# A change to a kernel

A Trainium2 kernel in raw Bass for eight cores. Each change is traced through the code before it is run; then its result is given, and at the end why.

## The inputs

From the reference program:

~~~python
kernel_name = 'mk_adj_preln_d1_adj_r2_325dd4'
~~~

The reference program's inputs, by name, type and shape, before any split over the cores:

~~~text
x: float32 [128, 120, 512]
adj: float32 [120, 120]
L0_gnn_W1: float32 [512, 128]
L0_gnn_b1: float32 [128]
L0_gnn_W2: float32 [128, 512]
L0_gnn_b2: float32 [512]
L0_gnn_g_w: float32 [128, 120]
L0_gnn_g_b: float32 [128]
L0_gnn_th_w: float32 [128, 120]
L0_gnn_th_b: float32 [128]
L0_gnn_ph_w: float32 [128, 120]
L0_gnn_ph_b: float32 [128]
L0_gnn_wo_w: float32 [120, 128]
L0_gnn_wo_b: float32 [120]
L0_gnn_bn_gamma: float32 [120]
L0_gnn_bn_beta: float32 [120]
L0_gnn_bn_mean: float32 [120]
L0_gnn_bn_var: float32 [120]
~~~

## The kernel

This version passes the check below. Parts that the changes do not touch are left out, as marked.

~~~python
import itertools
from contextlib import ExitStack
import numpy as np
import concourse.bass as bass
from concourse import mybir
from concourse.alu_op_type import AluOpType as ALU
F32, F32R = mybir.dt.float32, mybir.dt.float32r
ACT = mybir.ActivationFunctionType
AX = mybir.AxisListType.X
# ... lines 10 to 15 stand in the diff
STEPS = N - 2
FACTORS = 7
LEAF = 15
LEAF_AT = LEAF + 1
SWEEP_AT = LEAF_AT + 24
SLOTS = 12
SCHEDULE = (("D Lk", "X2", "S", "rS A1", "", "dp Lmax", "", "c", "cL", "e2", "t3 rE", "dlt"),
            ("", "", "", "", "den", "", "", "rden", "ns", "o", "nf o2", "thr rc2"))
LATE = ("D", "Lk", "X2")
LATE_FROM = 76
SWEEPS = 48
TRIED_FIRST, TRIED, TRIED_LAST = 10, 16, 8
TRIED_MOST = max(TRIED_FIRST, TRIED, TRIED_LAST)
REFINE, LEAF_REFINE = (1, 3), 2
RUN = 15
RUNS = N // RUN
EPS = 2.0 ** -24
LN_EPS = 1e-5
BN_EPS = 1e-5
def shape_constants():
    p = np.arange(P)[:, None]
    n = np.arange(N)[None, :]
    parts = {
        "ident": p == np.arange(P)[None, :],
        "ones": np.ones((P, P)),
# ... lines 41 to 54 left out
class Chain:
    def __init__(self, engine, sem):
        self.engine, self.sem, self.n = engine, sem, 0
# ... lines 58 to 60 left out
    def wait(self, back=0):
        if self.n > back:
            self.engine.wait_ge(self.sem, self.n - back)
    def link(self, ins):
        self.mark(ins)
        self.wait()
# ... lines 67 to 70 left out
def gnn_block(nc, x, adj, W1, b1, W2, b2, g_w, g_b, th_w, th_b, ph_w, ph_b, wo_w, wo_b,
              bn_gamma, bn_beta, bn_mean, bn_var, consts, out):
    _, at = shape_constants()
    with ExitStack() as ctx:
# ... lines 75 to 78 left out
        def sem(name):
            return ctx.enter_context(nc.semaphore(name))
        bank = [ctx.enter_context(nc.psum_tensor(f"bank{i}", [P, 512], F32)) for i in range(8)]
# ... lines 82 to 84 left out
        ident, ones, above = (const(k) for k in ("ident", "ones", "above"))
        last, index, row_no, frac, spread, tiny = (
            const(k) for k in ("last", "index", "row", "frac", "spread", "tiny"))
        w1_sb = sb("w1_sb", P, DC, HID)
        w2_sb = sb("w2_sb", P, D)
        b2_row = sb("b2_row", 1, D)
        b2_all = sb("b2_all", P, D)
        b1_col = sb("b1_col", P, 1)
        gwb = sb("gwb", P, N1)
        thb = sb("thb", P, N1)
        phb = sb("phb", P, N1)
        wo_sb = sb("wo_sb", P, HID)
        bn = sb("bn", P, 8)
        bnw = sb("bnw", P, 8)
        woS = sb("woS", P, HID)
# ... lines 100 to 102 left out
        id1 = sb("id1", P, N1)
# ... lines 104 to 109 left out
        F = sb("F", P, 3 * (STEPS + 2) + 1)
# ... lines 111 to 167 left out
        PP = sb("PP", P, RUN + 1, 2 * RUNS)
        rP = sb("rP", P, RUN + 1, 2 * RUNS)
# ... lines 170 to 183 left out
        Y = sb("Y", P, BATCH * HID)
        yb = sb("yb", P, 2, HID)
# ... lines 186 to 194 left out
        w2H = sbr("w2H", P, D)
        w2L = sbr("w2L", P, D)
        fw = sb("fw", P, 3, HID)
        fwH = sbr("fwH", P, 3, HID)
        fwL = sbr("fwL", P, 3, HID)
# ... lines 200 to 216 left out
        s_setv = sem("setup_on_dve")
        s_ls = sem("leaf_sign_ready")
        s_bn = sem("batch_norm_ready")
# ... lines 220 to 232 left out
        s_colp = sem("column_half_updated")
        s_col = sem("column_updated")
        s_pg = sem("p_ready")
        s_qg = sem("q_ready")
        s_row = sem("update_rows")
        s_xrow = sem("update_x_rows")
        s_rx = sem("x_rows_copied")
        s_Aq = sem("matrix_half_updated")
        s_A = sem("matrix_updated")
        s_end = sem("first_entry")
        s_T = sem("tridiagonal_row_ready_and_spread")
        s_V = sem("reflectors_ready")
        s_G = sem("reflector_dots")
        s_L = sem("reflector_factor_ready")
        s_pw = sem("power_product")
        s_pc = sem("power_copied")
        s_Q = sem("transform_ready")
        s_lw = sem("leaf_square_ready")
        s_ln = sem("leaf_normalised_and_squared")
        s_lr = sem("leaf_root_ready")
        s_leaf = sem("leaf_step")
        s_lm = sem("leaf_entry_before_last_ready")
        s_ld = sem("leaf_entries_multiplied")
        s_dp = sem("leaf_mean_ready")
# ... lines 257 to 262 stand in the diff
        s_lp = sem("sweeps_joined_on_dve")
        s_lq = sem("sweeps_joined_on_pe")
        s_tb = sem("leaf_results_turned_and_spread")
        s_lam = sem("largest_eigenvalue_spread")
        s_ind = sem("shifts_compared")
        s_cs = sem("shifts_counted")
        s_xl = [sem("x_loaded_0"), sem("x_loaded_1")]
        s_ysum = sem("row_sum_ready")
        s_ymean = sem("row_mean_ready")
        s_yrelu = sem("relu_ready")
        s_ysq = sem("square_sum_ready")
        s_yrstd = sem("rstd_ready")
        s_ytr = sem("relu_transposed")
        s_yev = sem("relu_transpose_copied")
        s_ymm = sem("first_product")
        s_pool = sem("pool_step")
        s_act = sem("act_step")
        s_fold = sem("folded_weights_ready")
        s_fp = sem("weights_turned_and_copied")
        s_ur = sem("vectors_turned_and_multiplied")
        s_hmm = sem("h_product")
        s_h = sem("h_ready")
        s_yb = sem("first_product_fetched")
        s_omm = sem("out_product")
# ... lines 287 to 321 left out
        def _(sp):
            sp.dma_start(A0[0:N, :], adj).then_inc(s_adj, 16)
            sp.dma_start(C[:, :], consts).then_inc(s_adj, 16)
            for i, v in enumerate((bn_gamma, bn_beta, bn_mean, bn_var, wo_b)):
                sp.dma_start(bn[0:N, i:i + 1], column(v, N)).then_inc(s_w, 16)
            sp.dma_start(b1_col[:, :], column(b1, HID)).then_inc(s_w, 16)
            for t, w, b in ((gwb, g_w, g_b), (thb, th_w, th_b), (phb, ph_w, ph_b)):
                sp.dma_start(t[:, 0:N], w).then_inc(s_w, 16)
                sp.dma_start(t[:, N:N1], column(b, HID)).then_inc(s_w, 16)
            sp.dma_start(wo_sb[0:N, :], wo_w).then_inc(s_w, 16)
            sp.dma_start(w1_sb[:, :, :], W1.rearrange("(c p) h -> p c h", p=P)).then_inc(s_w, 16)
            sp.dma_start(w2_sb[:, :], W2).then_inc(s_w, 16)
            sp.dma_start(b2_row[:, :], b2.rearrange("(o d) -> o d", o=1)).then_inc(s_w, 16)
# ... lines 335 to 343 left out
            for b in range(2, BATCH):
# ... lines 345 to 354 left out
            for b in range(2, BATCH):
                store(b - 2, b % 2)
                load_res(b, b % 2, True)
            for par in range(2):
                store(BATCH - 2 + par, par)
            for par in range(2):
                sp.wait_ge(s_st[par], 16 * (BATCH // 2))
        @block.vector
        def _(dve):
# ... lines 364 to 382 left out
            ch.mark(dve.tensor_copy(unit, ident[0:N, 0:N - 1][:, ::-1]))
            ch.mark(dve.tensor_reduce(col[0:N, 0:1], A, AX, ALU.add))
            ch.link(TT(L1[0:N, :], A, ident[0:N, 0:N], ALU.mult))
            ch.link(dve.tensor_reduce(col[0:N, 1:2], L1[0:N, :], AX, ALU.add))
            ch.link(TT(col[0:N, 2:3], col[0:N, 0:1], col[0:N, 1:2], ALU.subtract))
# ... lines 388 to 390 left out
            TS(L2[0:N, :], ident[0:N, 0:N], col[0:N, 7:8], None, ALU.mult).then_inc(s_setv, 1)
            ch.link(STT(out=L1[0:N, :], in0=ident[0:N, 0:N], scalar=col[0:N, 3:4], in1=A,
# ... lines 393 to 398 left out
            ch.link(TT(LQ[0:N, 0:N], bank[1][0:N, 0:N], LQ[0:N, 0:N], ALU.add))
            A1 = LQ[0:N, 0:N]
            ch.link(STT(out=A1, in0=A1, scalar=0.5, in1=ident[0:N, 0:N], op0=ALU.mult, op1=ALU.subtract))
# ... lines 402 to 604 left out
                ch.mark(STT(out=Q, in0=Q, scalar=-1e25, in1=pick, op0=ALU.max, op1=ALU.mult))
                yield
                ch.mark(STT(out=B, in0=B, scalar=-1e25, in1=pick, op0=ALU.max, op1=ALU.mult))
                yield
                ch.wait(back=1)
                ch.mark(dve.tensor_reduce(dn, Q, AX, ALU.add))
                yield
                ch.wait(back=1)
                ch.mark(dve.tensor_reduce(up, B, AX, ALU.add))
                yield
                ch.mark(TS(al, a, lam, None, ALU.subtract))
                yield
                ch.wait(back=1)
                ch.mark(dve.reciprocal(ev[:, 4, 0:n - 1], dn[:, 0:n - 1]))
                yield
                ch.mark(dve.reciprocal(ev[:, 3, 1:n], up[:, 1:n]))
                yield
            def runs_begin():
                ch.mark(dve.tensor_copy(NE[:, 0, :], nE2[:, 0:N]))
                ch.mark(dve.tensor_copy(NE[:, 1, 1:N], nE2[:, 1:N][:, ::-1]))
                ch.mark(dve.memset(NE[:, 1, 0:1], 0.0))
                ch.mark(dve.memset(ZZ[:, 0:2, :, :], 0.0))
                ch.mark(dve.memset(RR[:, :, 0:1], 1.0))
# ... lines 628 to 634 stand in the diff
                    return t.rearrange("p g (b i) -> p (g b) i", i=RUN)[:, :, i].unsqueeze(2).broadcast_to([P, 2 * RUNS, 2])
                ch.mark(TT(zs_[:, 0, :, :], ZZ[:, 0, :, :], at_(NE, 0), ALU.mult))
                for i in range(RUN):
                    if i == 0:
                        ch.wait(back=1)
                    else:
                        ch.wait()
                    ch.mark(TT(zt[:, :, :], ZZ[:, i + 1, :, :], at_(DD, i), ALU.mult))
                    if i + 1 < RUN:
                        ch.mark(TT(zs_[:, (i + 1) % 2, :, :], ZZ[:, i + 1, :, :], at_(NE, i + 1), ALU.mult))
                    ch.wait(back=1 if i + 1 < RUN else 0)
                    ch.mark(TT(ZZ[:, i + 2, :, :], zt[:, :, :], zs_[:, i % 2, :, :], ALU.add))
                ch.wait()
                ends = ZZ[:, RUN:RUN + 2, :, :].rearrange("p i (g b) v -> p i g b v", g=2)
                ch.mark(dve.reciprocal(rr[:, :], ends[:, 0, :, 0, 0]))
                ch.wait()
                ch.mark(STT(out=RR[:, :, 1], in0=rr[:, :], scalar=1e30, in1=ends[:, 1, :, 0, 0], op0=ALU.min, op1=ALU.mult))
                ch.wait()
                for b in range(1, RUNS - 1):
                    ch.mark(TT(ry[:, 0, :, :], ends[:, :, :, b, 0], RR[:, :, b].unsqueeze(1).broadcast_to([P, 2, 2]), ALU.mult))
                    ch.wait()
                    ch.mark(TT(ry[:, 1, :, :], ry[:, 0, :, :], ends[:, :, :, b, 1], ALU.add))
                    ch.wait()
                    ch.mark(dve.reciprocal(rr[:, :], ry[:, 1, 0, :]))
                    ch.wait()
                    ch.mark(STT(out=RR[:, :, b + 1], in0=rr[:, :], scalar=1e30, in1=ry[:, 1, 1, :], op0=ALU.min, op1=ALU.mult))
                    ch.wait()
# ... lines 662 to 668 stand in the diff
                def run_view(v):
                    return v.rearrange("p (b i) -> p b i", i=RUN)
                up, dn, ru, rd = (ev[:, i, 0:N] for i in range(1, 5))
                for g, q, r in ((0, dn, rd), (1, up[:, ::-1], ru[:, ::-1])):
                    ch.mark(STT(out=run_view(q), in0=side(rP, g, 0), scalar=1e25, in1=side(PP, g, 1), op0=ALU.min, op1=ALU.mult))
                    ch.mark(STT(out=run_view(r), in0=side(rP, g, 1), scalar=1e25, in1=side(PP, g, 0), op0=ALU.min, op1=ALU.mult))
            def twisted(ch, n, e, an, refine, al, ends_too):
                _, up, dn, ru, rd, z = (ev[:, i, 0:n] for i in range(6))
                ch.wait()
                gam, oh2 = ev[:, 6, 0:n], ev[:, 7, 0:n]
                cum = ev[:, 6, 1:n + 1]
                gs, yt, yb, Pd, Pu = (XB[:, i, 0:n] for i in range(5))
                FD, FU = XB[:, 5, 1:n + 1], XB[:, 6, 0:n]
                if ends_too:
                    ch.mark(dve.reciprocal(rd[:, n - 1:n], dn[:, n - 1:n]))
                    yield
                    ch.mark(dve.reciprocal(ru[:, 0:1], up[:, 0:1]))
                    yield
                ch.mark(TT(gam, dn, up, ALU.add))
                yield
                ch.wait()
                ch.mark(TT(gs, gam, al, ALU.subtract))
                yield
# ... lines 692 to 896 left out
            def begin_part(k, i):
                if (k, i) >= held[0] and next(begin, None) == "turn":
                    turns.append(k if i < 2 else k + 1)
                    held[0] = turns[-1], SLOTS - 3
# ... lines 901 to 969 left out
                did("S", dve.tensor_reduce(S, L0, AX, ALU.add))
            lc = Chain(dve, s_leaf)
            begin, held = leaf_begin(), [(LEAF_AT, SLOTS // 2)]
# ... lines 973 to 1051 left out
            ch.link(TT(TR[0:1, 1:1 + STEPS], TR[0:1, 1:1 + STEPS], xy[0:1, :], ALU.mult))
# ... lines 1053 to 1056 left out
            TT(V[0:N, :], ident[0:N, 1:N - 1][:, ::-1], V[0:N, :], ALU.subtract).then_inc(s_V, 1)
            dve.wait_ge(s_T, 2)
            ch.link(dve.tensor_copy(T[:, :], bank[3][:, 0:2 * N + 1]))
            VV = bank[2][0:STEPS, 0:STEPS]
            dve.wait_ge(s_G, 1)
            ch.link(TT(VL[0:STEPS, :], VV, ident[0:STEPS, 0:STEPS], ALU.mult))
            ch.link(dve.tensor_reduce(dg[0:STEPS, 0:1], VL[0:STEPS, :], AX, ALU.add))
            ch.link(dve.reciprocal(dg[0:STEPS, 1:2], dg[0:STEPS, 0:1]))
            ch.link(TS(dg[0:STEPS, 2:3], dg[0:STEPS, 1:2], -2.0, None, ALU.mult))
# ... lines 1066 to 1082 left out
            def leaf_signs():
# ... lines 1084 to 1298 left out
                lc.wait()
                lc.mark(TS(fac, fac, -1.0, None, ALU.add))
                yield
                lc.wait()
                lc.mark(TS(fac, fac, nz, 1.0, ALU.mult, ALU.add))
                yield
                lc.wait()
                dve.tensor_tensor(lf[:, 500:501], sgnS, fac, ALU.mult).then_inc(s_ls, 1)
                yield
            beside = itertools.chain(late_sweeps(), leaf_signs())
            for _ in bisect(ch, 2, N, a, e, an, bank[2][:, 0:1]):
                next(beside, None)
            for _ in beside:
                pass
            runs_begin()
            is_low, is_high, centre, quarter, reach_, step_, middle, move, below_ = (bi[:, i:i + 1] for i in range(14, 23))
            ch.mark(TT(is_high, is_high, is_low, ALU.subtract))
            ch.mark(TS(quarter, w, 0.25, None, ALU.mult))
            ch.mark(STT(out=centre, in0=w, scalar=0.5, in1=lo, op0=ALU.mult, op1=ALU.add))
            ch.wait(back=2)
            ch.mark(TS(is_low, is_high, 0.5, None, ALU.mult))
            ch.wait()
            ch.mark(STT(out=lam, in0=is_low, scalar=w, in1=centre, op0=ALU.mult, op1=ALU.add))
            ch.mark(TT(is_high, is_high, is_high, ALU.mult))
# ... lines 1323 to 1329 stand in the diff
            ch.wait()
            ch.mark(TS(negative, ev[:, 2, 0:N], 0.0, None, ALU.is_lt))
            ch.mark(TT(reach_, reach_, reach_, ALU.mult))
            ch.wait(back=1)
            ch.link(dve.tensor_reduce(below_, negative, AX, ALU.add))
            ch.link(TS(below_, below_, row_no, None, ALU.is_le))
            ch.link(TS(below_, below_, -2.0, 1.0, ALU.mult, ALU.add))
            ch.mark(STT(out=middle, in0=below_, scalar=step_, in1=centre, op0=ALU.mult, op1=ALU.add))
            for _ in twisted(ch, N, e, an, REFINE[0], DD[:, 0, :], False):
                pass
            ch.link(TT(move, lam, middle, ALU.subtract))
# ... lines 1341 to 1347 stand in the diff
            dve.wait_ge(s_setv, 5)
            dve.wait_ge(s_ls, 2)
            in_half = {}
            def done(name, ins):
                ch.mark(ins)
                in_half[name] = ch.n
            def need(*names):
                dve.wait_ge(s_v, max(in_half[name] for name in names))
            ch.wait()
            done("gaps", TS(dAB, dAB, lam, None, ALU.subtract))
            done("masses", dve.tensor_reduce(sgn[:, 0:8], al.rearrange("p (c i) -> p c i", i=LEAF), AX, ALU.add))
            done("ends_A", TT(zAB[:, 0, :], ec[:, 0:7, LEAF - 1], zc[:, 0:7, LEAF - 2], ALU.mult))
            need("gaps")
            done("rgaps", dve.reciprocal(dAB, dAB))
            done("ends_B", TT(zAB[:, 1, :], eN[:, 1:8, 0], zc[:, 1:8, 1], ALU.mult))
            need("masses")
            done("mass", dve.tensor_tensor_scan(sgn[:, 8:16], sgn[:, 0:8], sgn[:, 0:8], 0.0, ALU.add, ALU.bypass))
            done("turned", TT(cz, cz, zc[:, 1:8, 0], ALU.mult))
            need("rgaps", "ends_B")
            done("ends", TT(zAB, zAB, dAB, ALU.mult))
            need("mass")
            done("inA", TS(ia[:, 0, :], sgn[:, 8:15], half, None, ALU.is_gt))
            need("turned")
# ... lines 1371 to 1419 left out
            TS(dgs[0:N, :], ident[0:N, 0:N], t0[0:N], None, ALU.mult).then_inc(s_setv, 1)
            dve.wait_ge(s_ur, 4)
            STT(out=uiT[0:N, :], in0=bank[2][0:N, 0:N], scalar=t0[0:N], in1=ident[0:N, 0:N], op0=ALU.mult,
# ... lines 1423 to 1426 left out
            ch.mark(dve.tensor_copy(fw[0:N1, 2, 0:N], bank[5][0:N1, 0:N]))
            ch.mark(dve.tensor_copy(woU[:, :], bank[5][:, 128:128 + N]))
            ch.wait(back=1)
            ch.mark(upper(fwH[0:N1, 2, 0:N], fw[0:N1, 2, 0:N]))
            ch.wait()
            lower(fwL[0:N1, 2, 0:N], fw[0:N1, 2, 0:N], fwH[0:N1, 2, 0:N]).then_inc(s_fold, 1)
            def keep_out(b, par):
# ... lines 1434 to 1436 left out
                TT(outA[0:N, :], bank[1][0:N, :], b2_all[0:N, :], ALU.add).then_inc(s_o, 1)
# ... lines 1438 to 1440 left out
                upper(outH[0:N1, par, :], outA[0:N1, :]).then_inc(s_oh, 1)
# ... lines 1442 to 1444 left out
            def lower_psi_g(b, par):
                dve.wait_ge(s_ps, b + 1)
                lower(psiL[0:N1, par, :], bank[2][0:N1, 0:HALF], psiH[0:N1, par, :]).then_inc(s_psl, 1)
# ... lines 1448 to 1497 left out
            for b in range(1, BATCH - 1):
                turn(b, b % 2)
            turn(BATCH - 1, 1, more=False)
            sums(BATCH - 1, 1)
            lower_probs(BATCH - 1, 1)
            residual(BATCH - 1, 1)
        @block.scalar
        def _(act):
            RX = bank[6], bank[1]
            def p_term(k):
# ... lines 1508 to 1511 left out
                act.activation(RPS[0:n, k % 2, 0:n], bank[0][0:n, 0:n], ACT.Copy,
                               scale=F[0:n, 3 * k + 3:3 * k + 4]).then_inc(s_rx, 1)
            def x_term(k):
# ... lines 1515 to 1517 left out
                act.activation(RXS[0:n, k % 2, 0:n], RX[k % 2][0:n, 0:n], ACT.Copy,
                               scale=qg[0:n, k:k + 1]).then_inc(s_rx, 1)
# ... lines 1520 to 1522 left out
            def leaf_normal(s):
                act.wait_ge(s_leaf, rS_done[s])
                act.activation(lf[:, 48:48 + LEAF], REC[:, s + 1, 16:16 + LEAF], ACT.Copy, scale=rS).then_inc(s_ln, 1)
                act.wait_ge(s_dp, s + 1)
                act.activation(lf[:, 96:96 + LEAF], REC[:, s, 0:LEAF], ACT.Square, scale=-1.0,
                               bias=dp).then_inc(s_ln, 1)
            def leaf_sign(s):
                act.wait_ge(s_leaf, t3_done[s])
                act.activation(sd, t3, ACT.Sign, bias=tiny[0:1])
            def leaf_root(s):
                act.wait_ge(s_lw, s + 1)
                act.activation(root, dlt, ACT.Sqrt, scale=dlt, bias=e2).then_inc(s_lr, 1)
            def leaf_entries(s):
                act.wait_ge(s_lb, 2 * s + 1)
                act.activation(d_m, dlt, ACT.Identity, scale=2.0, bias=d_l).then_inc(s_lm, 1)
                act.wait_ge(s_lm, s + 1)
                act.activation(dd, d_m, ACT.Abs, scale=d_l).then_inc(s_ld, 1)
            for k in range(STEPS):
                act.wait_ge(s_dx, k + 1)
                act.activation(sq[0:N - 1 - k, k:k + 1], bank[3][0:N - 1 - k, 3:4], ACT.Sqrt,
                               scale=4.0).then_inc(s_sq, 1)
# ... lines 1544 to 1560 left out
            act.activation(VT[0:STEPS, :], bank[6][0:STEPS, 0:N][:, ::-1], ACT.Copy)
            act.activation(WT[0:STEPS, :], bank[6][0:STEPS, 0:N], ACT.Copy).then_inc(s_pc, 1)
            act.wait_ge(s_pw, 2)
            act.activation(PT[0:STEPS, 0, :], bank[2][0:STEPS, 128:128 + STEPS], ACT.Copy).then_inc(s_pc, 1)
            for j in range(FACTORS):
                act.wait_ge(s_pw, j + 3)
                if j < FACTORS - 1:
                    act.activation(WT[0:STEPS, :], bank[6][0:STEPS, 0:N], ACT.Copy)
                    act.activation(PW[0:STEPS, 1 - j % 2, :], bank[2][0:STEPS, 0:STEPS], ACT.Copy)
                    act.activation(PT[0:STEPS, 1 - j % 2, :], bank[2][0:STEPS, 128:128 + STEPS],
                                   ACT.Copy).then_inc(s_pc, 1)
                else:
                    act.activation(WT[0:STEPS, :], bank[6][0:STEPS, 0:N][:, ::-1], ACT.Copy,
                                   scale=dg[0:STEPS, 2:3]).then_inc(s_pc, 1)
            act.wait_ge(s_pw, FACTORS + 3)
            act.activation(QT[0:N, :], bank[5][0:N, 0:N], ACT.Copy).then_inc(s_Q, 1)
# ... lines 1577 to 1581 left out
            def row_sum(b, par):
# ... lines 1583 to 1585 left out
                act.activation(scr[0:N, :], xin[0:N, par, :], ACT.Copy,
                               accum_out=st[0:N, par, 0:1]).then_inc(s_ysum, 1)
            def relu_squares(b, par):
# ... lines 1589 to 1591 left out
                act.activation(rl[0:N, par, :], xin[0:N, par, :], ACT.Relu,
                               bias=st[0:N, par, 1:2]).then_inc(s_yrelu, 1)
                act.wait_ge(s_ysum, b + 1)
                if b >= 2:
                    act.wait_ge(s_pool, b + POOL0 - 1)
                act.activation(scr[0:N, :], xin[0:N, par, :], ACT.Square, bias=st[0:N, par, 1:2],
                               accum_out=st[0:N, par, 2:3]).then_inc(s_ysq, 1)
            def keep_relu_t(b, par):
                act.wait_ge(s_ytr, b + 1)
                if b >= 2:
                    act.wait_ge(s_ymm, b - 1)
                act.activation(rlT[:, par, :, :], bank[7][:, 0:DC * N].rearrange("p (c n) -> p c n", c=DC),
                               ACT.Copy).then_inc(s_yev, 1)
            def keep_first(b, par):
                act.wait_ge(s_ymm, b + 1)
                act.wait_ge(s_yrstd, b + 1)
                act.activation(Y[0:N, b * HID:(b + 1) * HID], bank[1][0:N, 0:HID], ACT.Copy,
                               scale=st[0:N, par, 5:6]).then_inc(s_act, 1)
            def ln_turn(k, par):
                if 0 <= k < BATCH:
                    keep_first(k, par)
                if k + 3 < BATCH:
                    row_sum(k + 3, 1 - par)
                if -2 <= k < BATCH - 2:
# ... lines 1616 to 1633 stand in the diff
            act.activation(Yt[0:N, :], bank[1][0:N, 0:N], ACT.Copy).then_inc(s_ur, 1)
            act.wait_ge(s_ur, 3)
            act.activation(UR[0:N, :], bank[2][0:N, 0:N], ACT.Copy).then_inc(s_ur, 1)
            def stage1(b, par):
                act.wait_ge(s_hmm, b + 1)
                if b >= 2:
                    act.wait_ge(s_omm, b - 1)
                act.activation(hTH[:, par, :], bank[1][:, 0:N], ACT.Relu, bias=b1_col[:, :])
                act.activation(hT[:, par, :], bank[1][:, 0:N], ACT.Relu, bias=b1_col[:, :]).then_inc(s_h, 1)
            def stage1b(b, par):
                act.wait_ge(s_psmm, b + 1)
                if b >= 2:
                    act.wait_ge(s_fmm, b - 1)
                act.activation(psiH[0:N1, par, :], bank[2][0:N1, 0:HALF], ACT.Copy).then_inc(s_ps, 1)
                act.wait_ge(s_gtmm, b + 1)
                if b >= 2:
                    act.wait_ge(s_fin, b - 1)
                act.activation(gTH[:, par, :, :], bank[3][:, 0:2 * N].rearrange("p (m n) -> p m n", m=2),
                               ACT.Copy).then_inc(s_gt, 1)
            def softmax(b, par):
                if b >= 1:
                    act.wait_ge(s_pn, 2 * b)
                    act.wait_ge(s_rs, b)
                for c in range(DC):
                    if c % 2 == 0:
                        act.wait_ge(s_mx, 2 * b + c // 2 + 1)
                    act.activation(pr[:, c, :], bank[4 + c // 2][:, HALF * (c % 2):HALF * (c % 2 + 1)],
                                   ACT.Exp, bias=nmax[:, par, c:c + 1],
                                   accum_out=ssum[:, par, c:c + 1]).then_inc(s_exp, 1)
            def stage2(b, par):
                if b >= 1:
                    act.wait_ge(s_fin, b)
                for m in range(2):
                    act.wait_ge(s_ptmm, 2 * b + m + 1)
                    act.activation(prH[:, m, :], bank[6 + m][:, :], ACT.Copy).then_inc(s_pt, 1)
# ... lines 1669 to 1677 left out
            for b in range(1, BATCH - 1):
                turn(b, b % 2)
            turn(BATCH - 1, 1, more=False)
            stage2(BATCH - 1, 1)
        @block.gpsimd
        def _(pool):
# ... lines 1684 to 1720 left out
                    pool.wait_ge(s_dp, s + 1)
                    pool.wait_ge(s_lb, 2 * s)
                    pool.tensor_tensor(d_l, dp, base, ALU.add).then_inc(s_lb, 1)
                elif s < SWEEPS:
                    pool.wait_ge(s_ns, s + 1)
                    pool.wait_ge(s_lb, 2 * s + 1)
                    pool.tensor_tensor(base, base, ns, ALU.subtract).then_inc(s_lb, 1)
            x_factor(0)
            for k in range(STEPS):
                c = slice(k, k + 1)
                m = N - 1 - k
                if k >= 1:
                    update(k - 1)
                pool.wait_ge(s_sb, k + 1)
                pool.wait_ge(s_rv, k + 1)
                pool.tensor_tensor(gam[0:m, c], SB[0:m, c], rv[0:m, c], ALU.mult).then_inc(s_gr, 1)
                pool.wait_ge(s_gr, 2 * k + 1)
                pool.tensor_tensor(gr[0:m, c], gam[0:m, c], rv[0:m, c], ALU.mult).then_inc(s_gr, 1)
                if k >= SWEEP_AT:
                    leaf_entry(k - SWEEP_AT)
            update(STEPS - 1)
            for half_sweep in range(STEPS - SWEEP_AT, 2 * SWEEPS):
                leaf_entry(half_sweep)
# ... lines 1744 to 1749 stand in the diff
                    pool.wait_ge(s_ysq, b - 1)
                pool.tensor_tensor(st[0:N, par, 1:2], st[0:N, par, 0:1], bi[0:N, 9:10],
                                   ALU.mult).then_inc(s_ymean, 1)
# ... lines 1753 to 1767 stand in the diff
            pool.wait_ge(s_bn, 1)
# ... lines 1769 to 1778 stand in the diff
                    pool.wait_ge(s_ptmm, 2 * b)
                for c in range(0, DC, DC // 2):
                    half_ = slice(c, c + DC // 2)
                    pool.tensor_tensor(prn[:, half_, :], pr[:, half_, :],
                                       rsum[:, par, half_].unsqueeze(2).broadcast_to([P, DC // 2, HALF]),
                                       ALU.mult).then_inc(s_pn, 1)
            def fetch(b, par):
                pool.wait_ge(s_act, b + 1)
                if b >= 2:
                    pool.wait_ge(s_hmm, b - 1)
                pool.tensor_copy(yb[0:N, par, :], Y[0:N, b * HID:(b + 1) * HID]).then_inc(s_yb, 1)
            def lower_out(b, par):
                pool.wait_ge(s_oh, b + 1)
                pool.tensor_tensor(outL[0:N1, par, :], outA[0:N1, :], outH[0:N1, par, :].bitcast(F32),
                                   ALU.subtract).then_inc(s_ol, 1)
            fetch(0, 0)
            fetch(1, 1)
            lower_out(0, 0)
            fetch(2, 0)
            lower_out(1, 1)
            normalise(0, 0)
            for b in range(2, BATCH - 2):
                fetch(b + 1, (b + 1) % 2)
                lower_out(b, b % 2)
                normalise(b - 1, (b - 1) % 2)
            fetch(BATCH - 1, 1)
            for b in (BATCH - 2, BATCH - 1):
                lower_out(b, b % 2)
                normalise(b - 1, (b - 1) % 2)
            normalise(BATCH - 1, 1)
        @block.tensor
        def _(pe):
# ... lines 1811 to 1813 left out
            mm(bank[0][0:N, 0:1], A0[0:N, :], ones[0:N, 0:1], start=True, stop=True).then_inc(s_setp, 1)
            pe.wait_ge(s_setv, 2)
            mm(bank[0][0:N, 0:N], ones[0:N, 0:N], L2[0:N, :], start=True, stop=True).then_inc(s_setp, 1)
            pe.wait_ge(s_setv, 3)
            pe.transpose(bank[1][0:N, 0:N], LQ[0:N, 0:N], ident[0:N, 0:N]).then_inc(s_setp, 1)
# ... lines 1819 to 1821 left out
            def count_shifts(call, n, to):
                pe.wait_ge(s_ind, call)
                mm(to[0:n], CC[0:N, 0:n], ones[0:N, 0:1], start=True, stop=True).then_inc(s_cs, 1)
            def spread_leaf():
                pe.wait_ge(s_lt, 2)
                mm(turned[:, 16:16 + 2 * LEAF + 1], ones[0:1, :], LR[0:1, :], start=True, stop=True).then_inc(s_lt, 1)
            def turn_leaf():
                pe.wait_ge(s_setv, 4)
                for i in range(3):
                    l_ = pe.transpose(turned[0:1, 64 + 16 * i:64 + 16 * i + LEAF], lv[0:LEAF, i:i + 1],
                                      ident[0:LEAF, 0:LEAF])
                l_.then_inc(s_tb, 1)
            def rows(k):
# ... lines 1835 to 1838 left out
                mm(bank[0][0:n, 0:n], spread(F[0:n, 3 * k + 4:3 * k + 5], n), ident[0:n, 0:n], start=True,
                   stop=True).then_inc(s_row, 1)
            def x_rows(k):
# ... lines 1842 to 1844 left out
                mm(RX[k % 2][0:n, 0:n], spread(F[0:n, 3 * k + 3:3 * k + 4], n), ident[0:n, 0:n], start=True,
                   stop=True).then_inc(s_xrow, 1)
            for k in range(STEPS):
# ... lines 1848 to 1860 left out
                if k == LEAF_AT - 1:
                    mm(turned[0:1, 0:1], LQ[0:N, N - 1:N], ident[0:N, N - 1:N], start=True, stop=True).then_inc(s_lt, 1)
# ... lines 1863 to 1870 left out
                mm(bank[5][0:m, k:k + 1], spread(cols[0:m, k:k + 1] if k >= 1 else LQ[0:m, m - 1:m], m), ident[0:m, m - 1:m], start=True,
# ... lines 1872 to 1874 left out
            mm(bank[3][0:1, 16:17], LQ[0:N, N - 1:N], ident[0:N, N - 1:N], start=True, stop=True).then_inc(s_end, 1)
            pe.wait_ge(s_T, 1)
            mm(bank[3][:, 0:2 * N + 1], ones[0:1, :], TR[0:1, :], start=True, stop=True).then_inc(s_T, 1)
            pe.wait_ge(s_V, 1)
            pe.transpose(bank[6][0:STEPS, 0:N], V[0:N, :], ident[0:N, 0:N]).then_inc(s_pw, 1)
            mm(bank[2][0:STEPS, 0:STEPS], V[0:N, :], V[0:N, :], start=True, stop=True).then_inc(s_G, 1)
            def reflectors():
                pe.wait_ge(s_L, 1)
                pe.transpose(bank[2][0:STEPS, 128:128 + STEPS], PW[0:STEPS, 0, :],
                             ident[0:STEPS, 0:STEPS]).then_inc(s_pw, 1)
# ... lines 1885 to 1893 left out
                mm(bank[5][0:N, 0:N], ident[0:N, 0:N], ident[0:N, 0:N], start=True, stop=False)
                mm(bank[5][0:N, 0:N], VT[0:STEPS, :], WT[0:STEPS, :], start=False, stop=True).then_inc(s_pw, 1)
            def transposes(b, par):
# ... lines 1897 to 1899 left out
                for c in range(DC):
                    last_ = pe.transpose(bank[7][:, c * N:(c + 1) * N], rl[0:N, par, c * P:(c + 1) * P],
                                         ident[0:N, 0:N])
                last_.then_inc(s_ytr, 1)
            def first_begin(b, par):
                pe.wait_ge(s_yev, b + 1)
                if b >= 1:
                    pe.wait_ge(s_act, b)
                for c in range(DC // 2):
                    mm(bank[1][0:N, 0:HID], rlT[:, par, c, :], w1_sb[:, c, :], start=c == 0, stop=False,
                       skip_group_check=True)
            def first_end(b, par):
                for c in range(DC // 2, DC):
                    last_ = mm(bank[1][0:N, 0:HID], rlT[:, par, c, :], w1_sb[:, c, :], start=False,
                               stop=c == DC - 1, skip_group_check=True)
                last_.then_inc(s_ymm, 1)
            def turn_sweeps():
                pe.wait_ge(s_Q, 1)
                pe.wait_ge(s_rec, 16)
                for i in range(2):
                    pe.transpose(bank[5][0:LEAF, 64 * i:64 * i + SWEEPS], RS[0:SWEEPS, 16 * i:16 * i + LEAF],
                                 ident[0:SWEEPS, 0:SWEEPS])
                pe.wait_ge(s_lp, 1)
                mm(bank[6][0:LEAF, 0:3 * (SWEEPS + 1)], ones[0:1, 0:LEAF],
                   RW[0:1, 1:4, :].rearrange("o g s -> o (g s)"), start=True, stop=True).then_inc(s_lq, 1)
            def join_sweeps():
                for g in range(4):
                    pe.wait_ge(s_lp, g + 2)
                    mm(bank[5][0:LEAF, 128:129], ones[0:LEAF, 0:LEAF],
                       PK[0:LEAF, 5, (g + 1) * SWEEPS // 4:(g + 1) * SWEEPS // 4 + 1], start=True, stop=True).then_inc(s_lq, 1)
                pe.wait_ge(s_lp, 6)
                mm(bank[3][0:1, 0:SWEEPS], ones[0:LEAF, 0:1], PK[0:LEAF, 3, 0:SWEEPS], start=True, stop=True)
                for i, v in enumerate((0, 1, 3)):
                    l_ = pe.transpose(bank[3][0:1, 64 + 16 * i:64 + 16 * i + LEAF], PC[0:LEAF, v:v + 1],
                                      ident[0:LEAF, 0:LEAF])
                l_.then_inc(s_lq, 1)
# ... lines 1936 to 1941 stand in the diff
            transposes(0, 0)
            transposes(1, 1)
            join_sweeps()
            pe.wait_ge(s_w1, 1)
# ... lines 1946 to 1951 stand in the diff
                    first_begin(k + 1, (k + 1) % 2)
# ... lines 1953 to 1963 stand in the diff
            pe.transpose(bank[1][0:N, 0:N], z, ident[0:N, 0:N]).then_inc(s_ur, 1)
            mm(bank[7][:, 0:1], last[0:N, :], lam, start=True, stop=True).then_inc(s_lam, 1)
            pe.wait_ge(s_ur, 2)
            mm(bank[2][0:N, 0:N], Yt[0:N, :], QT[0:N, :], start=True, stop=True).then_inc(s_ur, 1)
            pe.wait_ge(s_setv, 6)
            pe.wait_ge(s_ur, 4)
            mm(bank[1][0:N, 0:N], UR[0:N, :], dgs[0:N, :], start=True, stop=True).then_inc(s_setp, 1)
            pe.wait_ge(s_setv, 7)
            pe.wait_ge(s_fold, 1)
            mm(bank[5][0:N1, 0:N], id1[0:N, :], uiT[0:N, :], start=True, stop=True)
            mm(bank[5][:, 128:128 + N], woS[0:N, :], uiT[0:N, :], start=True, stop=True).then_inc(s_setp, 1)
            pe.wait_ge(s_setv, 8)
            def parts(to, a, b, start=True, stop=True):
                for i, (p, q) in enumerate(((0, 0), (1, 0), (0, 1))):
                    l_ = mm(to, a[p], b[q], start=start and i == 0, stop=stop and i == 2)
                return l_
            def h_of(b, par):
                if b >= 1:
                    pe.wait_ge(s_o, b)
                pe.wait_ge(s_yb, b + 1)
                mm(bank[1][:, 0:N], yb[0:N, par, :], U[0:N, :], start=True, stop=True).then_inc(s_hmm, 1)
            def out_of(b, par):
                pe.wait_ge(s_hl, b + 1)
                parts(bank[1][0:N, :], (hTH[:, par, :], hTL[:, par, :]), (w2H[:, :], w2L[:, :])).then_inc(s_omm, 1)
            def phi_g(b, par):
                pe.wait_ge(s_oh, b + 1)
                if b == 0:
                    pe.wait_ge(s_fold, 2)
# ... lines 1992 to 1994 left out
                oh_, ol_ = outH[0:N1, par, :], outL[0:N1, par, :]
                wh = [fwH[0:N1, i, :] for i in range(2)]
                wl = [fwL[0:N1, i, :] for i in range(2)]
# ... lines 1998 to 2004 left out
            def psi_gt(b, par):
                pe.wait_ge(s_ph, b + 1)
                mm(bank[2][0:N1, 0:HALF], thb[:, :], phP[:, par, :], start=True, stop=True).then_inc(s_psmm, 1)
# ... lines 2008 to 2012 left out
            def scores(b, par):
# ... lines 2014 to 2016 left out
                for c in range(DC):
                    cs_ = slice(c * P, (c + 1) * P)
                    l_ = parts(bank[4 + c // 2][:, HALF * (c % 2):HALF * (c % 2 + 1)],
                               (outH[0:N1, par, cs_], outL[0:N1, par, cs_]),
                               (psiH[0:N1, par, :], psiL[0:N1, par, :]))
                l_.then_inc(s_fmm, 1)
            def turn_probs(b, par):
                if b >= 1:
                    pe.wait_ge(s_ptl, 2 * b)
                for h in range(2):
                    pe.wait_ge(s_pn, 2 * b + h + 1)
                    for m in range(2):
                        for c in range(h * DC // 2, (h + 1) * DC // 2):
                            l_ = pe.transpose(bank[6 + m][:, c * P:(c + 1) * P],
                                              prn[:, c, m * P:(m + 1) * P], ident[:, :])
                        if h == 1:
                            l_.then_inc(s_ptmm, 1)
            def final_a(b, par):
                if b >= 1:
                    pe.wait_ge(s_res, b)
                parts(bank[0][0:N, :], (fwH[0:N1, 2, 0:N], fwL[0:N1, 2, 0:N]),
                      (outH[0:N1, par, :], outL[0:N1, par, :]), stop=False).then_inc(s_fa, 1)
# ... lines 2039 to 2062 left out
            for b in range(1, BATCH - 1):
                turn(b, b % 2)
            turn(BATCH - 1, 1, more=False)
            final_a(BATCH - 1, 1)
            turn_probs(BATCH - 1, 1)
            final_b(BATCH - 1, 1)
# ... lines 2069 to 2071 left out
def kernel(**inputs):
# ... lines 2073 to 2078 left out
    for name in _INS:
# ... lines 2080 to 2082 left out
        shape = (BATCH, N, D) if name == "x" else a.shape
# ... lines 2084 to 2087 left out
    args.append(nc.dram_tensor("out_0_dram", (BATCH, N, D), _mybir.dt.float32, kind="ExternalOutput").ap())
    gnn_block(nc, *args)
    x_all = arrays["in_x_dram"]
    in_maps = [{**arrays, "in_x_dram": _np.ascontiguousarray(x_all[c * BATCH:(c + 1) * BATCH])} for c in range(CORES)]
    r = _run(nc, in_maps, core_ids=list(range(CORES)))
    return _np.concatenate([r.results[c]["out_0_dram"] for c in range(CORES)], axis=0)
~~~

## The check

Each version is built for the chip and then run in the instruction-level simulator with its race detector on. The run must end, and the outputs must be finite and agree with the reference within bounds. A version can fail by a data race, a semaphore race, a deadlock, NaN or inf, wrong values, a read of memory that it has not written, or a refusal by the build. The simulator fills memory that was never written with NaN and refuses most reads of bytes that still belong to an earlier tile. The race detector takes semaphore waits and drains, with what follows from them, as order. Queue order serves between TensorE's matmuls and transposes, except in the row-tile case below; on another engine it does not order a compute instruction's write after an earlier compute instruction's read, whatever the distance. It also counts as data races, when nothing orders them, two engines on one PSUM bank and 32-partition quadrant, reads included; two matmuls from different row tiles of one tiling mode into one bank and quadrant; and two Pool instructions in which different Q7 cores both read or both write the same 16 partitions, the cores being counted from each operand's start partition. A wait on an engine's compute instruction covers its earlier compute instructions. Most reads of SBUF or PSUM bytes last written under another tensor's name are refused, padding included.

## Change 1, to the kernel above

~~~diff
--- before.py
+++ after.py
@@ -10,6 +10,7 @@
 P = 128
 N, D, HID, CORES = 120, 512, 128, 8
 BATCH = 128 // CORES
+HELD = BATCH - 3
 N1 = N + 1
 DC = D // P
 HALF = D // 2
@@ -257,6 +258,7 @@
         s_ns = sem("leaf_shift_ready")
         s_lb = sem("leaf_entry_ready")
         s_begin = sem("leaf_begin_step")
+        s_near = sem("last_factorisation_done")
         s_lt = sem("leaf_row_ready_and_spread")
         s_rd = sem("sweeps_done")
         s_rec = sem("sweeps_turned")
@@ -628,7 +630,7 @@
                 ch.wait()
                 ch.mark(dve.memset(ZZ[:, 1, :, 0:1], 1.0))
                 ch.mark(dve.memset(ZZ[:, 0, :, 1:2].rearrange("p (g b) v -> p g b v", g=2)[:, :, 1:RUNS, :], 1.0))
-            def factors(a):
+            def factors(a, held):
                 ch.mark(TS(DD[:, 0, :], a, lam, None, ALU.subtract))
                 ch.mark(TS(DD[:, 1, :], a[:, ::-1], lam, None, ALU.subtract))
                 def at_(t, i):
@@ -662,7 +664,12 @@
                 by_run = RR[:, :, :].rearrange("p g b -> p (g b)").unsqueeze(1).broadcast_to([P, RUN + 1, 2 * RUNS])
                 ch.link(TT(PP[:, :, :], ZZ[:, 1:RUN + 2, :, 0], by_run, ALU.mult))
                 ch.link(STT(out=PP[:, :, :], in0=PP[:, :, :], scalar=0.0, in1=ZZ[:, 1:RUN + 2, :, 1], op0=ALU.add, op1=ALU.add))
-                ch.link(TS(rP[:, :, :], PP[:, :, :], 1e-37, None, ALU.add))
+                guarded = TS(rP[:, :, :], PP[:, :, :], 1e-37, None, ALU.add)
+                if held:
+                    ch.link(guarded)
+                else:
+                    guarded.then_inc(s_near, 1)
+                    dve.wait_ge(s_near, 1)
                 ch.link(dve.reciprocal(rP[:, :, :], rP[:, :, :]))
                 def side(t, g, lo_):
                     return t[:, lo_:lo_ + RUN, g * RUNS:(g + 1) * RUNS].rearrange("p i b -> p b i")
@@ -1323,7 +1330,7 @@
             ch.wait()
             ch.mark(STT(out=reach_, in0=is_high, scalar=1.0, in1=quarter, op0=ALU.add, op1=ALU.mult))
             ch.mark(STT(out=step_, in0=is_high, scalar=-1.0, in1=quarter, op0=ALU.add, op1=ALU.mult))
-            factors(a)
+            factors(a, True)
             dve.wait_ge(s_tb, 2)
             dve.tensor_copy(sgn[0:N, 120:121], bank[3][0:N, 0:1]).then_inc(s_ls, 1)
             negative = rP.rearrange("p i b -> p (i b)")[:, 0:N]
@@ -1341,7 +1348,7 @@
             ch.link(TT(below_, move, move, ALU.mult))
             ch.link(STT(out=move, in0=below_, scalar=reach_, in1=move, op0=ALU.is_le, op1=ALU.mult))
             ch.link(TT(lam, move, middle, ALU.add))
-            factors(a)
+            factors(a, False)
             for _ in twisted(ch, N, e, an, REFINE[1], DD[:, 0, :], False):
                 pass
             TS(half, t0, 0.5, None, ALU.mult).then_inc(s_setv, 1)
@@ -1616,18 +1623,22 @@
                     keep_relu_t(k + 2, par)
                 if k + 3 < BATCH:
                     relu_squares(k + 3, 1 - par)
+            def fold():
+                act.wait_ge(s_fp, 1)
+                act.activation(fw[0:N1, 0:2, :], bank[3][0:N1, 0:2 * HID].rearrange("p (g h) -> p g h", g=2), ACT.Copy)
+                act.activation(fwH[0:N1, 0:2, :], bank[3][0:N1, 0:2 * HID].rearrange("p (g h) -> p g h", g=2), ACT.Copy)
+                act.activation(b2_all[:, :], bank[4][:, :], ACT.Copy)
+                act.activation(w2H[:, :], w2_sb[:, :], ACT.Copy)
+                act.wait_ge(s_bn, 4)
+                act.activation(woS[0:N, :], wo_sb[0:N, :], ACT.Copy, scale=bnw[0:N, 1:2])
+                act.activation(id1[0:N, 0:N], ident[0:N, 0:N], ACT.Copy)
+                act.activation(id1[0:N, N:N1], bnw[0:N, 3:4], ACT.Identity, scale=bnw[0:N, 1:2],
+                               bias=bn[0:N, 1:2]).then_inc(s_fp, 1)
             for k in range(-3, BATCH):
+                if k + 3 == HELD:
+                    fold()
+                    act.wait_ge(s_near, 1)
                 ln_turn(k, k % 2)
-            act.wait_ge(s_fp, 1)
-            act.activation(fw[0:N1, 0:2, :], bank[3][0:N1, 0:2 * HID].rearrange("p (g h) -> p g h", g=2), ACT.Copy)
-            act.activation(fwH[0:N1, 0:2, :], bank[3][0:N1, 0:2 * HID].rearrange("p (g h) -> p g h", g=2), ACT.Copy)
-            act.activation(b2_all[:, :], bank[4][:, :], ACT.Copy)
-            act.activation(w2H[:, :], w2_sb[:, :], ACT.Copy)
-            act.wait_ge(s_bn, 4)
-            act.activation(woS[0:N, :], wo_sb[0:N, :], ACT.Copy, scale=bnw[0:N, 1:2])
-            act.activation(id1[0:N, 0:N], ident[0:N, 0:N], ACT.Copy)
-            act.activation(id1[0:N, N:N1], bnw[0:N, 3:4], ACT.Identity, scale=bnw[0:N, 1:2],
-                           bias=bn[0:N, 1:2]).then_inc(s_fp, 1)
             act.wait_ge(s_setv, 5)
             act.activation(bi[:, 7:8], bi[:, 3:4], ACT.Sqrt).then_inc(s_setup, 1)
             act.wait_ge(s_ur, 1)
@@ -1744,6 +1755,11 @@
             pool.wait_ge(s_w, 16 * WEIGHTS)
             pool.tensor_scalar(w1_sb[:, :, :], w1_sb[:, :, :], float(D) ** 0.5, 1.0, ALU.mult,
                                ALU.mult).then_inc(s_w1, 1)
+            def fold():
+                pool.wait_ge(s_fp, 2)
+                pool.tensor_tensor(w2L[:, :], w2_sb[:, :], w2H[:, :].bitcast(F32), ALU.subtract)
+                pool.tensor_tensor(fwL[0:N1, 0:2, :], fw[0:N1, 0:2, :], fwH[0:N1, 0:2, :].bitcast(F32),
+                                   ALU.subtract).then_inc(s_fold, 1)
             def ln(b, par):
                 pool.wait_ge(s_ysum, b + 1)
                 if b >= 2:
@@ -1753,15 +1769,13 @@
                 pool.wait_ge(s_ysq, b + 1)
                 pool.tensor_tensor(st[0:N, par, 3:4], st[0:N, par, 2:3], bi[0:N, 10:11],
                                    ALU.add).then_inc(s_pool, 1)
+                if b == HELD - 1:
+                    fold()
                 pool.wait_ge(s_pool, b + POOL0 + 1)
                 if b >= 2:
                     pool.wait_ge(s_act, b - 1)
                 pool.tensor_tensor(st[0:N, par, 5:6], st[0:N, par, 3:4], bi[0:N, 8:9],
                                    ALU.pow).then_inc(s_yrstd, 1)
-            ln(0, 0)
-            ln(1, 1)
-            for b in range(2, BATCH):
-                ln(b, b % 2)
             gamma, mean, var, bias = (bn[0:N, i:i + 1] for i in (0, 2, 3, 4))
             pool.tensor_tensor(bnw[0:N, 0:1], var, bi[0:N, 13:14], ALU.add).then_inc(s_bn, 1)
             pool.tensor_tensor(bnw[0:N, 3:4], bias, mean, ALU.subtract).then_inc(s_bn, 1)
@@ -1769,10 +1783,10 @@
             pool.tensor_tensor(bnw[0:N, 2:3], bnw[0:N, 0:1], bi[0:N, 8:9], ALU.pow).then_inc(s_bn, 1)
             pool.wait_ge(s_bn, 3)
             pool.tensor_tensor(bnw[0:N, 1:2], bnw[0:N, 2:3], gamma, ALU.mult).then_inc(s_bn, 1)
-            pool.wait_ge(s_fp, 2)
-            pool.tensor_tensor(w2L[:, :], w2_sb[:, :], w2H[:, :].bitcast(F32), ALU.subtract)
-            pool.tensor_tensor(fwL[0:N1, 0:2, :], fw[0:N1, 0:2, :], fwH[0:N1, 0:2, :].bitcast(F32),
-                               ALU.subtract).then_inc(s_fold, 1)
+            ln(0, 0)
+            ln(1, 1)
+            for b in range(2, BATCH):
+                ln(b, b % 2)
             def normalise(b, par):
                 pool.wait_ge(s_rs, b + 1)
                 if b >= 1:
@@ -1936,6 +1950,11 @@
             def spread_sign():
                 pe.wait_ge(s_ls, 1)
                 mm(bank[3][0:N, 0:1], ones[0:1, 0:N], lf[0:1, 500:501], start=True, stop=True).then_inc(s_tb, 1)
+            def fold_begin():
+                pe.wait_ge(s_ls, 2)
+                pe.transpose(bank[3][0:N1, 0:HID], gwb[:, :], ident[:, :])
+                pe.transpose(bank[3][0:N1, HID:2 * HID], phb[:, :], ident[:, :])
+                mm(bank[4][:, :], ones[0:1, :], b2_row[0:1, :], start=True, stop=True).then_inc(s_fp, 1)
             reflectors()
             count_shifts(2, N, bank[2][:, 0:1])
             turn_sweeps()
@@ -1946,6 +1965,8 @@
             first_begin(0, 0)
             first_end(0, 0)
             for k in range(BATCH):
+                if k == HELD - 3:
+                    fold_begin()
                 if k + 2 < BATCH:
                     transposes(k + 2, k % 2)
                 if k + 1 < BATCH:
@@ -1953,11 +1974,6 @@
                     first_end(k + 1, (k + 1) % 2)
                 if k == 4:
                     spread_sign()
-            pe.wait_ge(s_ls, 2)
-            pe.wait_ge(s_act, BATCH)
-            pe.transpose(bank[3][0:N1, 0:HID], gwb[:, :], ident[:, :])
-            pe.transpose(bank[3][0:N1, HID:2 * HID], phb[:, :], ident[:, :])
-            mm(bank[4][:, :], ones[0:1, :], b2_row[0:1, :], start=True, stop=True).then_inc(s_fp, 1)
             pe.wait_ge(s_fp, 2)
             z, lam = ev[0:N, 5, 0:N], bi[0:N, 5:6]
             pe.wait_ge(s_setv, 5)
~~~

### Trace

1. Hunks in order.
- HELD = 16 - 3 = 13.
- New semaphore s_near.
- factors gains a flag `held`. Its last guard on rP either links on the DVE chain or increments s_near, with a DVE wait for 1.
- First call: True. Second call: False.
- ACT: the fold block (fw, fwH, b2_all, w2H, woS, id1; banks 3 and 4) moves from after all ln_turn calls to before the turn with k + 3 == 13, followed by a wait on s_near.
- Pool: fold (w2L, fwL, s_fold) moves into ln(12), and the bnw block moves before ln(0).
- PE: fold_begin is called at k == 10. The old block after the loop goes, together with `pe.wait_ge(s_act, BATCH)`.

2. Does the s_near split leave rP unordered? `guarded.then_inc(s_near, 1)` is followed by `dve.wait_ge(s_near, 1)`, then `ch.link(dve.reciprocal(rP...))`. The reciprocal reads completed data and marks the chain itself. The call with False happens once, so s_near goes 0 to 1. No chain count was promised for the replaced instruction, because the chain counts in `mark`. ACT waits for the same 1, and no wait can be met by a different increment.

3. Can ACT's fold deadlock? ACT runs turns k = -3..9 first.
- Turn 9 does keep_first(9), row_sum(12), keep_relu_t(11) and relu_squares(12).
- keep_first(9) needs s_ymm 10, given by first_end(9) in PE trip 8, and s_yrstd 10 from ln(9).
- keep_relu_t(11) needs s_ytr 12, given by transposes(11) in PE trip 9.
- relu_squares(12) needs the mean from the start of ln(12), which comes before Pool's fold.
- ACT then waits for s_fp 1. PE reaches fold_begin at trip 10, after first_begin(10), which needs s_act 10. That is keep_first(9), already done, and s_yev 11 comes from turn 8.

4. PE's fold_begin waits for s_ls 2, the DVE copy out of bank[3] after factors(a, True). That copy needs s_tb 2 from spread_sign at trip 4, which precedes trip 10. DVE then goes on to s_near, and the printed lines on that path wait on nothing from ACT. No cycle is found there.

5. Pool in ln(12): it waits for s_ysq 13 (relu_squares(12), before ACT's fold), writes st column 3, then waits for s_fp 2. That value is PE's one plus ACT's one. ACT's fold needs s_bn 4, now produced before ln(0), so it cannot be stuck behind Pool's own wait. After fold, ln(12) waits for s_act 11. That is keep_first(10) in ACT turn 10, needing s_ymm 11 (PE trip 9) and s_yrstd 11 (ln(10)). All of these are reachable. If bnw had stayed after the ln calls there would have been a cycle; the move closes it.

6. Moved bnw block: it reads bn, loaded by DMA, after `pool.wait_ge(s_w, 16 * WEIGHTS)`, which stands ahead. The constants in bi columns 8 and 13 are written in lines left out. The last ln trips (13..15) use the same st buffers with unchanged waits.

7. Banks 3 and 4 at fold_begin: bank 3's last printed reader is the DVE copy behind s_ls 2. ACT reads banks 3 and 4 after s_fp 1, while PE's later trips write banks 7 and 1. Some other users of bank 4 are left out. The operands are the old ones, so legality does not change: Pool touches SBUF only, and PE writes PSUM only.

8. The removed PE wait. Which later instructions did `pe.wait_ge(s_act, BATCH)` protect? s_act 16 is the increment of keep_first(15): `act.activation(Y[...], bank[1][0:N, 0:HID], ACT.Copy, ...)`, the last ACT read of bank[1] in this phase. After the loop PE now does `pe.wait_ge(s_fp, 2)`, `pe.wait_ge(s_setv, 5)`, then `pe.transpose(bank[1][0:N, 0:N], z, ident[0:N, 0:N])`. The hunk ends exactly at the wait on s_setv, and the transpose is the next line, so no hidden wait lies between.

9. Does any remaining wait cover keep_first(15)?
- In the loop, first_begin(15) runs at trip 14 with `pe.wait_ge(s_act, b)`, so it gets s_act 15, which is keep_first(14). Trip 15 issues nothing: k + 2 and k + 1 are both past BATCH.
- s_fp 2: ACT now raises it before turn 10, whereas keep_first(15) is in turn 15. Formerly it came after every turn and would itself have covered the read. This cover is gone too.
- s_setv 5: incremented by DVE on `TS(half, ...)` after the last twisted. No printed DVE line up to there waits on s_act or on ACT's last turns. Part of twisted is left out, but its printed parts use only the DVE chain.
- s_near runs from DVE to ACT, the wrong direction for this order.

10. Could data dependence supply the order? keep_first(15) needs s_ymm 16 (PE's own) and s_yrstd 16 (Pool ln(15)). Nothing returns to PE from it. z comes from DVE's ev. So the ACT read of bank[1] partitions 0..119 and the PE write of the same bank and quadrants are unordered. The Trainium skill's page on PSUM says that TensorE writing while ScalarE reads one bank and quadrant is a collision, and that the hardware does not arbitrate. In time they may really meet: ACT holds turns 10..15 until s_near, while DVE has only twisted left before s_setv 5.

11. Bank 7 by comparison: `mm(bank[7][:, 0:1], last...)` follows first_begin(15), whose s_yev 16 covers keep_relu_t(15). That one is closed. ACT's own later `Yt` copy from bank[1] follows on s_ur 1, and the PE products into bank[1] after it sit behind s_ur 4. Only the transpose is exposed.

12. Weighing: the semaphore cycles all unwind, and the counts of s_fp, s_bn and s_fold hold. The open place is bank[1], read by keep_first(15) and overwritten by the z transpose, with both former covers (s_act 16 and the late s_fp 2) lost. It does not depend on which finishes first, because no wait orders them. The forecast is a data race on PSUM bank 1. What remains uncertain is an unseen DVE wait inside the left-out part.

Verdict before the run: it fails with a data race (chance of passing: 12 in 100).

### Result

The version failed with a data race.

~~~text
PsumBankConflict: PSUM bank conflict (core 0): PE WRITE(bank1) and the earlier Activation READ(bank1) both use PSUM bank 1, partitions 0-31, and nothing orders them: the earlier instruction is Activation instruction #752 and engine PE is only synchronized with Activation instructions through #751.
Prior Instruction I-11396 : ACT Activation wait:S[rstd_ready]>=16 out=[dt.float32@Y_set+1920:[[2048, 120], [1, 128]]] in=[dt.float32@bank1_set:[[512, 120], [1, 128]], 0, dt.float32@st_set+13:[[16, 120], [1, 1]], 0] func=ActivationFunctionType.Copy  update:S[act_step]++1
Current Instruction I-16493 :  PE Matmult wait:S[setup_on_dve]>=5 out=[dt.float32@bank1_set:[[512, 120], [1, 120]]] in=[dt.float32@C_set:[[652, 120], [1, 120]], dt.float32@ev_set+610:[[976, 120], [1, 120]]] start_tensor_calc=True stop_tensor_calc=True is_transpose=True tile_size=(128, 128) tile_position=(0, 0)  update:S[vectors_turned_and_multiplied]++1
~~~

## Trying a fix

Step 9 found it: Activation #752 waits for rstd_ready 16, so it is keep_first(15), and PE knows Activation only through #751. I-16493 is the z transpose into bank1. The deleted `pe.wait_ge(s_act, BATCH)` must return after the PE loop.

~~~diff
--- before.py
+++ after.py
@@ -1975,4 +1975,5 @@
                 if k == 4:
                     spread_sign()
+            pe.wait_ge(s_act, BATCH)
             pe.wait_ge(s_fp, 2)
             z, lam = ev[0:N, 5, 0:N], bi[0:N, 5:6]
~~~

s_act reaches 16 only when keep_first(15) completes, so the transpose follows that read of bank 1. No cycle appears: keep_first(15) needs s_ymm 16, issued by PE before the new wait, and s_yrstd 16 from Pool, while s_near comes from DVE before s_setv 5. No count changes. The remaining risk is a second fault from the moved fold or the bnw block in left-out lines, which seems small since the run got past both. Chance of passing: 90 in 100.

The patched version passed the check.

The run confirms that the restored wait orders the transpose after `keep_first(15)` and that no second fault shows in the check; the patched version was not run on a chip. It cures the fault. No PE instruction between the new wait and the transpose does matrix work, and the moved fold stays whole. The same line just before the transpose would serve equally.

## Why change 1 failed

The deciding rule is in the Trainium skill's PSUM page: a TensorE write and a ScalarE read on one bank and quadrant must be ordered. Before the change, s_act 16 and an s_fp 2 raised after ACT's last turn both protected this read. By that page a chip does not arbitrate: if the two overlap it raises PSUM_COLLISION and the reader mostly gets wrong data.

The trace in hindsight. The forecast was right, with the pair and bank that it named. Steps 8 and 9 decided it.

Step 10 misstates one detail: after the increment of s_near, DVE still has the reciprocal of rP and the four products at the end of `factors` to run before twisted, so it has more than "only twisted left" before s_setv 5. The missing order does not depend on that.

The result settles the doubt in steps 9 and 12 about an unseen DVE wait, since PE was synchronised only through #751. The patched version's pass supports the unwound cycles of steps 3 to 5. Step 6 (bi columns) and step 7 (other users of bank 4) rested on left-out lines, and the pass leaves no objection from the checker there.

To carry over. When a block with its semaphore increment moves earlier on one engine, list what another engine's wait on it used to cover, and check each later access to the same buffer or PSUM bank against the accesses that the wait ordered before it, above all where an explicit wait is deleted too.
